# A change to a kernel

A Trainium2 kernel in raw Bass for eight cores. Each change is traced through the code before it is run; then its result is given, and at the end why.

## The inputs

From the reference program:

~~~python
kernel_name = 'mk_recurrent_d1_jaxref_2048_9c1908'
def setup_inputs(seed: int = 0):
    np.random.seed(seed)
    _w = jnp.asarray
    def _L0_attn_setup():
        import jax, jax.numpy as jnp
        import numpy as np
        B, T, FEATS, HEAD = (2, 2048, 2048, 16)
        DIM_HEAD = FEATS // HEAD
        EPS = float(jnp.finfo(jnp.float32).eps)
        def _rms_norm(u, g):
            return u * jax.lax.rsqrt(jnp.mean(u * u, axis=-1, keepdims=True) + EPS) * g
        key = jax.random.key(seed)
        kx, kw = jax.random.split(key)
        x = jax.random.normal(kx, (B, T, FEATS), dtype=jnp.float32)
        W = jax.random.normal(kw, (FEATS, FEATS), dtype=jnp.float32) / np.sqrt(FEATS)
        g1 = jnp.ones((DIM_HEAD,), dtype=jnp.float32)
        g2 = jnp.ones((DIM_HEAD,), dtype=jnp.float32)
        g3 = jnp.ones((DIM_HEAD,), dtype=jnp.float32)
        return {'x': x, 'W': W, 'g1': g1, 'g2': g2, 'g3': g3}
    _L0_attn_in = _L0_attn_setup()
    def _L0_ffn_setup():
        import jax, jax.numpy as jnp
        import numpy as np
        HIDDEN = 2048
        INTER = 8192
        B, S = (4, 1024)
        def _qmatmul(x, w_int8, scale):
            y = jnp.einsum('bsh,ho->bso', x, w_int8.astype(x.dtype))
            return y * scale
        key = jax.random.key(seed)
        ks = jax.random.split(key, 7)
        x = jax.random.normal(ks[0], (B, S, HIDDEN), dtype=jnp.float32)
        w_gate = jax.random.randint(ks[1], (HIDDEN, INTER), -128, 128, dtype=jnp.int32).astype(jnp.int8)
        w_up = jax.random.randint(ks[2], (HIDDEN, INTER), -128, 128, dtype=jnp.int32).astype(jnp.int8)
        w_down = jax.random.randint(ks[3], (INTER, HIDDEN), -128, 128, dtype=jnp.int32).astype(jnp.int8)
        s_gate = jax.random.uniform(ks[4], (INTER,), dtype=jnp.float32) * 0.02 + 0.001
        s_up = jax.random.uniform(ks[5], (INTER,), dtype=jnp.float32) * 0.02 + 0.001
        s_down = jax.random.uniform(ks[6], (HIDDEN,), dtype=jnp.float32) * 0.02 + 0.001
        return {'x': x, 'w_gate': w_gate, 'w_up': w_up, 'w_down': w_down, 's_gate': s_gate, 's_up': s_up, 's_down': s_down}
    _L0_ffn_in = _L0_ffn_setup()
    _d = {
        "L0_attn_x": _L0_attn_in["x"],
        "L0_attn_W": _L0_attn_in["W"],
        "L0_attn_g1": _L0_attn_in["g1"],
        "L0_attn_g2": _L0_attn_in["g2"],
        "L0_attn_g3": _L0_attn_in["g3"],
        "L0_ffn_w_gate": _L0_ffn_in["w_gate"],
        "L0_ffn_w_up": _L0_ffn_in["w_up"],
        "L0_ffn_w_down": _L0_ffn_in["w_down"],
        "L0_ffn_s_gate": _L0_ffn_in["s_gate"],
        "L0_ffn_s_up": _L0_ffn_in["s_up"],
        "L0_ffn_s_down": _L0_ffn_in["s_down"],
    }
    _x0 = _d["L0_attn_x"]
    _d["L0_attn_x"] = jax.random.normal(jax.random.fold_in(jax.random.key(seed), 1), (4, 2048, 2048), dtype=_x0.dtype)
    del _x0
    return _d
~~~

## The kernel

This version passes the check below. Parts that the changes do not touch are left out, as marked.

~~~python
import numpy as np
import ml_dtypes
import concourse.bass as bass
import concourse.mybir as mybir
from concourse.bass_utils import run_bass_kernel_spmd
from contextlib import ExitStack
F32 = mybir.dt.float32
BF16 = mybir.dt.bfloat16
I8 = mybir.dt.int8
AF = mybir.ActivationFunctionType
AX = mybir.AxisListType
ALU = mybir.AluOpType
KB = 1024
NTB = 16
NH = 16
NT = 2048
NC = 2048
# ... lines 18 to 25 stand in the diff
    "cs_done", "cs_copied", "s_all", "rs_set", "sel_set", "f_high", "f_set", "f_turned", "frow_set", "f_spread", "fbc_set", "z_set", "y_done", "y_set",
    "early_gate", "early_up", "early_tanh", "early_gated", "early_fused",
# ... lines 28 to 31 left out
def build():
    nc = bass.Bass("TRN2", target_bir_lowering=False)
    x_in = nc.dram_tensor("x_in", [NT, NC], F32, kind="ExternalInput")
# ... lines 35 to 39 left out
    wgu_in = nc.dram_tensor("wgu_in", [64, 128, 2, 16, 128], I8, kind="ExternalInput")
# ... lines 41 to 48 left out
    def sb(name, shape, dtype, off):
        return nc.alloc_sbuf_tensor_at(name, shape, dtype, offset=base + off)
    xnT_lo = sb("xnT_lo", [128, 16, 1024], BF16, 0)
    rn = sb("rn", [128, 16, 2048], BF16, 32 * KB)
    whT = sb("whT", [128, 16, 2048], BF16, 96 * KB)
    E = sb("E", [128, 24, 1024], BF16, 96 * KB)
    fuse_a = sb("fuse_a", [128, 4, 1024], BF16, 192 * KB)
# ... lines 56 to 61 stand in the diff
    sd_bc = sb("sd_bc", [128, 2048], F32, 0)
    xr_t = [sb(f"xr_t{i}", [128, 512], F32, 8 * KB + i * 2 * KB) for i in range(4)]
    s_sb = [sb(f"s_sb{i}", [128, 512], BF16, 16 * KB + i * KB) for i in range(4)]
    dsc = [sb(f"dsc{i}", [128, 512], F32, 20 * KB + i * 2 * KB) for i in range(2)]
# ... lines 66 to 79 stand in the diff
        (160, 164, 168, 172, 128, 132, 136, 140, 104))]
    w_sq = [sb(f"w_sq{i}", [128, 512], F32, 203 * KB + i * 2 * KB) for i in range(2)]
    s_stage = [sb(f"s_stage{i}", [128, 2048], BF16, 96 * KB + i * 4 * KB) for i in range(2)]
    sml = 200 * KB
    gv = sb("gv", [128, 4], F32, sml + 64)
    ln_part = [sb(f"ln_part{i}", [128, 4, 6], F32, sml + 640 + 128 * i) for i in range(2)]
# ... lines 86 to 88 left out
    S2 = [sb(f"S2_{i}", [128, 16], F32, sml + 320 + 64 * i) for i in range(2)]
# ... lines 90 to 94 left out
    eps = sb("eps", [128, 2], F32, sml + 32)
    rmsS = [sb(f"rmsS{i}", [128, 4], F32, sml + 896 + 32 * i) for i in range(2)]
    rsv = [sb(f"rsv{i}", [128, 8], F32, sml + 960 + 32 * i) for i in range(2)]
    sgv = sb("sgv", [128, 64], F32, sml + 1024)
    suv = sb("suv", [128, 64], F32, sml + 1280)
    ident = sb("ident", [128, 128], BF16, sml + 1536)
# ... lines 101 to 111 stand in the diff
        wd_ld = [ctx.enter_context(nc.semaphore(f"wd_in{i}")) for i in range(8)]
        xr_ld = [ctx.enter_context(nc.semaphore(f"xr_in{i}")) for i in range(4)]
# ... lines 114 to 118 left out
        UNITS = ([(tb, q) for q in range(4) for tb in range(4)]
                 + [(tb, q) for tb in range(4, 14) for q in range(4)]
# ... lines 121 to 132 stand in the diff
        def slot_of(s):
            if s < 16:
# ... lines 135 to 138 left out
        EARLY = 20
        Y_SLOT = (8, 9, 10, 11, 12, 13, 14, 15, 16, 17, 19, 20, 22, 23)
        FILL = (1, 1, 3, 1, 3, 3, 3, 3, 2, 2, 2, 2, 1, 1, 1, 1, 1, 1, 0, 0, 0, 0, 0, 0)
        FILL_0 = (3,) * 16 + (4,) + (2,) * 6 + (0,)
# ... lines 143 to 150 stand in the diff
            if blk < 4:
                return fuse_a[:, blk, :]
            if blk < 6:
# ... lines 154 to 162 stand in the diff
                return rn[:, 2 * min(fc, 7) + half, 1024:2048]
            return ws[fc - 7 if fc else 8][:, 1024 * half:1024 * (half + 1)]
        @block.tensor
        def pe(t):
# ... lines 167 to 187 stand in the diff
                for k in range(16):
                    if tb == 0 and k % 8 == 0:
                        t.wait_ge(wt_ld[2 * q + k // 8], 16)
                    lhsT = (xnT_lo[:, k, 128 * tb:128 * (tb + 1)] if tb < 8
                            else xnT_t[tb % 2][:, k, :])
                    mm = t.matmul(PS[:, pofs:pofs + 512], lhsT,
# ... lines 194 to 201 stand in the diff
                    t.wait_ge(sem["z_set"], 16 * h + row + 1)
                if m == 0:
                    t.wait_ge(sem["fbc_set"], h + 1)
                mm = t.matmul(PS[:, 3072 + 512 * n:3584 + 512 * n],
                              rn[:, h, 128 * row_block(row):128 * (row_block(row) + 1)],
                              E[:, e_slot(h, row), 512 * n:512 * (n + 1)],
# ... lines 208 to 231 stand in the diff
                              start=(k == 0), stop=(k == 15))
                if m == 15:
                    mm.then_inc(sem["early_gate"], 1)
                elif m == 31:
                    mm.then_inc(sem["early_up"], 1)
            def y_row(h, row):
                for n in range(2):
                    y_matmul(h, 2 * row + n)
            def turn_f(h):
                t.wait_ge(sem["f_set"], h + 1)
                t.wait_ge(sem["early_fused"], h + 2)
                t.matmul(PS[0:16, 2560:2688], f_hl[:, :], ident[:, :],
                         start=True, stop=True).then_inc(sem["f_turned"], 1)
            def spread_f(h):
                t.wait_ge(sem["frow_set"], h + 1)
                if h >= 1:
# ... lines 248 to 253 stand in the diff
                mm.then_inc(sem["f_spread"], 1)
            t.wait_ge(sem["consts_set"], 3)
            for h in range(NH):
                t.wait_ge(sem["rnTq_set"], h + 1)
                fill = 0
# ... lines 259 to 266 stand in the diff
                    for n in range(2):
                        mm = t.matmul(
                            PS[:, 1024 * (s % 2) + 512 * n:1024 * (s % 2) + 512 * (n + 1)],
# ... lines 270 to 272 left out
                    mm.then_inc(sem["att_done"], 1)
                    if h >= 1:
# ... lines 275 to 283 left out
                        if s in Y_SLOT:
                            y_row(h - 1, Y_SLOT.index(s))
                    else:
# ... lines 287 to 297 stand in the diff
                            mm.then_inc(sem["cs_done"], 1)
            t.wait_ge(sem["exp_done"], SLOTS * NH)
            y_row(NH - 2, 14)
            y_row(NH - 2, 15)
            for m in range(32):
                if m == 4:
                    turn_f(NH - 1)
                elif m == 12:
                    spread_f(NH - 1)
# ... lines 307 to 317 stand in the diff
                if tb == 1:
                    t.wait_ge(sem["early_fused"], EARLY)
                elif tb >= 2:
                    t.wait_ge(sem["s_staged"], tb - 1)
                for fc in WS_ORDER:
                    if tb == 0:
# ... lines 324 to 326 left out
                        if fc == 15:
                            t.wait_ge(sem["y_set"], NH)
                    lhsT = rn[:, fc, 128 * tb:128 * (tb + 1)]
                    for n in range(4):
                        mm = t.matmul(
                            PS[:, pofs + 512 * n:pofs + 512 * (n + 1)],
# ... lines 333 to 350 stand in the diff
                             start=(k == 0), stop=(k == 15))
                for k in range(16):
                    mm = t.matmul(PS[:, pg + 512:pg + 1024], w[:, 1, k, :],
                                  xnT_lo[:, k, 512 * half:512 * (half + 1)],
                                  start=(k == 0), stop=(k == 15))
                mm.then_inc(sem["gu_done"], 1)
            for oc in range(4):
                for q in range(12):
                    grp = 16 * oc + q
# ... lines 360 to 370 stand in the diff
                        if rt == 7:
                            mm.then_inc(sem["dn_group"], 1)
                for rt in range(8):
                    for q in range(12, 16):
                        grp = 16 * oc + q
# ... lines 376 to 384 stand in the diff
                        if q == 15:
                            mm.then_inc(sem["dn_done"], 1)
                        elif rt == 7:
                            mm.then_inc(sem["dn_group"], 1)
        @block.vector
        def dve(v):
            def gains():
                v.wait_ge(sem["small_in"], 112)
                v.tensor_mul(gv[:, 2:3], gv[:, 0:1], gv[:, 1:2]).then_inc(sem["gq_set"], 1)
                v.wait_ge(sem["gq_set"], 1)
                v.tensor_scalar_mul(gv[:, 2:3], gv[:, 2:3], 0.08838834764831843).then_inc(sem["gq_set"], 1)
# ... lines 396 to 403 left out
                v.tensor_scalar(shift[:, 0:1], shift[:, 0:1], -(128.0 ** 0.5), 64.0,
                                ALU.mult, ALU.add).then_inc(sem["shift_set"], 1)
                v.wait_ge(sem["shift_set"], 1)
                v.tensor_scalar_min(shift[:, 1:2], shift[:, 0:1], 0.0).then_inc(sem["shift_set"], 1)
                v.tensor_scalar_mul(hsg[:, :], sgv[:, 0:16], 0.5).then_inc(sem["gq_set"], 1)
# ... lines 409 to 418 stand in the diff
                v.bn_aggr(ln_mv[tb % 2][:, :], ln_part[tb % 2][:, :, :]).then_inc(sem["ln_mean"], 1)
# ... lines 420 to 425 stand in the diff
                             bass.AP(w_sq[i % 2], 0, [[512, 128], [128, 4], [1, 128]]),
                             axis=AX.X).then_inc(sem["w_red"], 1)
            def norm(i):
                tb, q = UNITS[i]
                v.wait_ge(sem["w_rs"], 2 * i + 2)
                v.tensor_tensor(
                    bass.AP(rn, 4 * q * 2048 + tb * 128, [[32768, 128], [2048, 4], [1, 128]]),
                    bass.AP(PS, unit_bank(i), [[4096, 128], [128, 4], [1, 128]]),
                    bass.AP(rsv[i % 2], 0, [[8, 128], [1, 4], [0, 128]]),
# ... lines 435 to 447 stand in the diff
                                    gv[:, 2:3]).then_inc(sem["rnTq_set"], 1)
            def row_sums(h):
                v.wait_ge(sem["exp_done"], SLOTS * (h + 1))
                v.wait_ge(sem["cs_copied"], h + 1)
                v.tensor_add(Sc[:, :], S1[h % 2][:, :], S2[h % 2][:, :]).then_inc(sem["s_all"], 1)
# ... lines 453 to 461 left out
            def rows_of_f(h):
# ... lines 463 to 465 left out
                v.tensor_copy(frow[:, :], PS[0:16, 2560:2688]).then_inc(sem["frow_set"], 1)
            def keep_f(h):
# ... lines 468 to 470 left out
                v.tensor_copy(f_bc[:, :], PS[:, 3072:4096]).then_inc(sem["fbc_set"], 1)
            def scale_row(h, row):
# ... lines 473 to 475 left out
                v.scalar_tensor_tensor(
                    E[:, e_slot(h, row), :], f_bc[:, :], rS[h % 2][:, rb:rb + 1],
                    E[:, e_slot(h, row), :], ALU.add, ALU.mult).then_inc(sem["z_set"], 1)
            def result(h):
# ... lines 480 to 503 stand in the diff
                            ALU.add).then_inc(sem["sel_set"], 1)
            for h in range(NH):
# ... lines 506 to 522 left out
                if h >= 1:
# ... lines 524 to 526 left out
                    for row in range(12, 15):
                        scale_row(h - 1, row)
                else:
# ... lines 530 to 536 stand in the diff
                    early_product(1)
            row_sums(NH - 1)
            result(NH - 2)
            rows_of_f(NH - 1)
# ... lines 541 to 550 stand in the diff
            result(NH - 1)
            for tb in range(8):
                v.wait_ge(sem["s_done"], tb + 1)
                if tb >= 2:
# ... lines 555 to 566 stand in the diff
                    fuse_at(blk)[:, 512 * half:512 * (half + 1)], PS[:, pu:pu + 512],
                    suv[:, blk:blk + 1], silu_t[u % 2][:, :],
                    ALU.mult, ALU.mult).then_inc(sem["fuse_set"], 1)
            v.wait_ge(sem["sd_in"], 16)
            def scale_bank(i):
                oc, rt = divmod(i, 8)
# ... lines 573 to 579 stand in the diff
                v.wait_ge(sem["dn_silu"], i + 1)
                v.wait_ge(sb_ld[i % 4], 16 * (i // 4 + 1))
                v.tensor_tensor(dsc[i % 2][:, :], dsl[i % 2][:, :], s_sb[i % 4][:, :],
                                ALU.mult).then_inc(sem["dn_gated"], 1)
# ... lines 584 to 587 left out
                v.tensor_tensor(outs_t[i % 2][:, :], dsc[i % 2][:, :], xr_t[i % 4][:, :],
                                ALU.add).then_inc(sem["dn_out"], 1)
# ... lines 590 to 596 left out
        def act(s):
# ... lines 598 to 602 left out
            s.dma_start(out=gr2[:, :], in_=bass.AP(g2_in, 0, [[0, 128], [1, 128]])).then_inc(sem["small_in"], 16)
# ... lines 604 to 609 stand in the diff
                s.activation(sc[:, 0:1], mv[:, 1:2], AF.Ln, bias=eps[:, 0:1],
                             scale=1.0).then_inc(sem["ln_rstd"], 1)
                s.wait_ge(sem["ln_rstd"], 3 * tb + 1)
                s.activation(sc[:, 0:1], sc[:, 0:1], AF.Exp, bias=0.0,
                             scale=-0.5).then_inc(sem["ln_rstd"], 1)
                s.wait_ge(sem["ln_rstd"], 3 * tb + 2)
# ... lines 616 to 624 stand in the diff
                if i >= 2:
                    s.wait_ge(sem["rn_set"], i - 1)
                s.activation(rsv[i % 2][:, 0:4], rmsS[i % 2][:, :], AF.Ln, bias=eps[:, 1:2],
                             scale=1.0).then_inc(sem["w_rs"], 1)
                s.wait_ge(sem["w_rs"], 2 * i + 1)
# ... lines 630 to 665 stand in the diff
                for sl in range(SLOTS):
# ... lines 667 to 669 left out
                    if first:
                        dst, total = scores, S2[h % 2][:, rb:rb + 1]
                    else:
                        dst, total = E[:, e_slot(h, (rb + 8) % 16), :], S1[h % 2][:, rb:rb + 1]
                    s.activation(dst, scores, AF.Exp, bias=shift[:, 1:2], scale=1.0,
                                 accum_out=total).then_inc(sem["exp_done"], 1)
                    if h == 0 and sl in (6, 16):
# ... lines 677 to 687 stand in the diff
                s.activation(silu_t[u % 2][:, :], PS[:, pg:pg + 512], AF.Silu,
                             bias=0.0, scale=sgv[:, blk:blk + 1]).then_inc(sem["silu_set"], 1)
            for i in range(32):
# ... lines 691 to 693 left out
                s.activation(dsl[i % 2][:, :], dsc[i % 2][:, :], AF.Silu,
# ... lines 695 to 709 stand in the diff
            turn(0)
            for h in range(1, NH):
# ... lines 712 to 714 left out
            for tb in range(8):
                y.wait_ge(sem["s_staged"], tb + 1)
                y.dma_start(out=s_dram[128 * tb:128 * (tb + 1), :],
# ... lines 718 to 724 stand in the diff
                oc, rt = divmod(i, 8)
# ... lines 726 to 733 left out
            for i in range(32):
                oc, rt = divmod(i, 8)
# ... lines 736 to 743 left out
        def pool(g):
# ... lines 745 to 751 stand in the diff
                    g.wait_ge(wt_ld[i - 3], 16)
                g.dma_start(out=whT[:, 8 * kh:8 * kh + 8, 512 * q:512 * (q + 1)],
                            in_=wt_in[1024 * kh:1024 * (kh + 1),
                                      512 * q:512 * (q + 1)].rearrange(
                                "(k p) c -> p k c", k=8)).then_inc(wt_ld[i], 16)
            def load_wgu(blk):
                if blk >= 2:
                    g.wait_ge(wgu_ld[wgu_place(blk)], 16 * (wgu_loads(blk) - 1))
                g.dma_start(out=wgu[wgu_place(blk)][:, :, :, :],
                            in_=wgu_in[blk, :, :, :, :]).then_inc(wgu_ld[wgu_place(blk)], 16)
            def load_ws(fc):
                for half in range(2):
# ... lines 764 to 781 stand in the diff
            g.wait_ge(sem["y_done"], NH - 1)
# ... lines 783 to 802 stand in the diff
                    if seen % 16 == 0:
                        g.wait_ge(sem["dn_done"], seen // 2)
                    g.wait_ge(wd_ld[grp % 8], 16 * (grp // 8))
                g.dma_start(out=wdb[grp % 8][:, :, :],
                            in_=wd_in[grp, :, :, :]).then_inc(wd_ld[grp % 8], 16)
# ... lines 808 to 847 left out
        in_maps.append(dict(common, x_in=xc))
# ... lines 849 to 855 left out
~~~

## The check

Each version is built for the chip and then run in the instruction-level simulator with its race detector on. The run must end, and the outputs must be finite and agree with the reference within bounds. A version can fail by a data race, a semaphore race, a deadlock, NaN or inf, wrong values, a read of memory that it has not written, or a refusal by the build. The simulator fills memory that was never written with NaN and refuses most reads of bytes that still belong to an earlier tile.

## Change 1, to the kernel above

~~~diff
--- before.py
+++ after.py
@@ -18,8 +18,9 @@
 ITOT = 8192
 SEMAPHORES = (
     "ident_in", "small_in", "consts_set", "gq_set",
-    "x_in0", "x_in1", "x_in2",
-    "ln_part", "ln_mean", "ln_set", "ln_rstd", "xn_set", "xn_turned", "xnT_set",
+    "x_in0", "x_in1", "x_in2", "x_in3", "x_in4", "xT_in0", "xT_in1",
+    "first_in0", "first_in1", "first_gate", "first_up", "first_tanh", "first_gated", "first_fused",
+    "ln_part", "ln_mean", "ln_set", "ln_rstd", "xn_set", "xn_turned", "xnT_set", "xnT_copied",
     "w_done", "w_sq", "w_red", "w_rs", "rn_set",
     "shift_max", "shift_set",
     "rnT_in0", "rnT_in1", "rnTq_set", "att_done", "exp_done",
@@ -56,6 +57,9 @@
     fuse_b = sb("fuse_b", [128, 2, 1024], BF16, 203 * KB)
     fuse_c = sb("fuse_c", [128, 2, 1024], BF16, 156 * KB)
     fuse_d = sb("fuse_d", [128, 56, 1024], BF16, 32 * KB)
+    fuse_e = sb("fuse_e", [128, 1024], BF16, 150 * KB)
+    wgu_first = [sb(f"wgu_first{i}", [128, 2, 16, 128], BF16, 80 * KB + i * 8 * KB)
+                 for i in range(2)]
     wgu = [sb(f"wgu{i}", [128, 2, 16, 128], BF16, 160 * KB + i * 8 * KB) for i in range(4)]
     wdb = [sb(f"wdb{i}", [128, 4, 512], BF16, 160 * KB + i * 4 * KB) for i in range(8)]
     silu_t = [sb(f"silu_t{i}", [128, 512], F32, 144 * KB + 2 * KB * i) for i in range(2)]
@@ -66,14 +70,13 @@
     dsl = [sb(f"dsl{i}", [128, 512], F32, 24 * KB + i * 2 * KB) for i in range(2)]
     outs_t = [sb(f"outs_t{i}", [128, 512], F32, 28 * KB + i * 2 * KB) for i in range(2)]
     x_t = [sb(f"x_t{i}", [128, 2048], F32, o)
-           for i, o in enumerate((160 * KB, 168 * KB, 192 * KB))]
+           for i, o in enumerate((160 * KB, 168 * KB, 192 * KB, 32 * KB))]
     xn_t = [sb(f"xn_t{i}", [128, 2048], BF16, 176 * KB + i * 4 * KB) for i in range(2)]
     xnT_t = [sb(f"xnT_t{i}", [128, 16, 128], BF16, 184 * KB + i * 4 * KB) for i in range(2)]
     rnT = [sb(f"rnT{i}", [128, 16, 128], BF16, 160 * KB + i * 4 * KB) for i in range(2)]
     rnTq = [sb(f"rnTq{i}", [128, 16, 128], BF16, 168 * KB + i * 4 * KB) for i in range(2)]
     f_bc = sb("f_bc", [128, 1024], F32, 144 * KB)
     sel = sb("sel", [16, 8, 128], BF16, 148 * KB)
-    frow = sb("frow", [16, 128], BF16, 150 * KB)
     early_e = sb("early_e", [128, 512], F32, 152 * KB)
     early_g = sb("early_g", [128, 512], F32, 154 * KB)
     ws = [sb(f"ws{i}", [128, 2048], BF16, o * KB) for i, o in enumerate(
@@ -101,11 +104,13 @@
     gr1 = sb("gr1", [128, 128], F32, sml + 1792)
     hsg = sb("hsg", [128, 16], F32, sml + 2816)
     hgu = sb("hgu", [128, 16], F32, sml + 2976)
+    frow = sb("frow", [16, 128], BF16, sml + 1792)
     gr2 = sb("gr2", [128, 128], F32, sml + 2304)
     with ExitStack() as ctx:
         PS = ctx.enter_context(nc.psum_tensor("PS", [128, 4096], F32))
         sem = {n: ctx.enter_context(nc.semaphore(n)) for n in SEMAPHORES}
-        x_ld = [sem["x_in0"], sem["x_in1"], sem["x_in2"]]
+        x_ld = [sem["x_in0"], sem["x_in1"], sem["x_in2"], sem["x_in3"]]
+        xT_ld = [sem["xT_in0"], sem["xT_in1"]]
         wt_ld = [ctx.enter_context(nc.semaphore(f"wt_in{i}")) for i in range(8)]
         ws_ld = [ctx.enter_context(nc.semaphore(f"ws_in{i}")) for i in range(16)]
         wgu_ld = [ctx.enter_context(nc.semaphore(f"wgu_in{i}")) for i in range(4)]
@@ -121,12 +126,14 @@
                  + [(14, 0), (14, 1), (15, 0), (15, 1), (14, 2), (14, 3), (15, 2), (15, 3)])
         def unit_bank(i):
             return 512 * ((i + 2) % 6)
-        def turned_behind(i):
-            if 12 <= i < 56:
-                return ((4 + (i - 12) // 4, (i - 12) % 4),)
-            if i in (56, 57):
-                return ((15, 2 * (i - 56)), (15, 2 * (i - 56) + 1))
-            return ()
+        def x_place(tb):
+            return tb if tb < 4 else tb % 2
+        def x_landed(tb):
+            return 16 if tb < 4 else 16 * ((tb - 4) // 2 + 2)
+        def last_unit(tb):
+            return max(i for i, (tile, q) in enumerate(UNITS) if tile == tb)
+        def turn_bank(tb, grp):
+            return (2 + 4 * (tb % 2) + grp) % 8
         SLOTS = 24
         def row_block(row):
             return (row + 8) % 16
@@ -143,8 +150,11 @@
         SUMS = {17: (0,), 18: (1, 2), 19: (3,), 20: (4,), 21: (5, 6), 22: (7,)}
         def unit_in(h):
             return h + 1
+        def U(e):
+            return (1, 3)[e] if e < 2 else e + 2
+        LATE = EARLY + 2
         def wgu_place(blk):
-            return 2 + blk % 2 if blk < 10 else (blk - 8) % 4
+            return 2 + blk % 2 if blk < 11 else blk % 4
         def wgu_loads(blk):
             return sum(wgu_place(b) == wgu_place(blk) for b in range(blk + 1))
         def fuse_at(blk):
@@ -154,9 +164,17 @@
                 return fuse_b[:, blk - 4, :]
             if blk < 8:
                 return fuse_c[:, blk - 6, :]
-            return fuse_d[:, (1, 3, 0, 2)[blk - 8] if blk < 12 else blk - 8, :]
-        def early_bank(u):
-            return 512 * {1: 6, 17: 0, 18: 2}.get(u, 4)
+            if blk == 10:
+                return fuse_e[:, :]
+            return fuse_d[:, {8: 1, 9: 3, 11: 0, 12: 2}.get(blk, blk - 9), :]
+        def early_bank(e):
+            return 512 * {0: 6, 17: 0, 18: 2}.get(e, 4)
+        def sums_at(h):
+            return 2048 if h else 3072
+        def late_bank(u):
+            return 1024 * ((u - LATE) % 4)
+        def down_bank(rt):
+            return 512 * ((rt + 4) % 8)
         WS_ORDER = tuple(range(1, 16)) + (0,)
         def ws_half(fc, half):
             if 1 <= fc < 7 or fc == 15:
@@ -167,21 +185,34 @@
             t.wait_ge(sem["ident_in"], 16)
             def turn_xn(tb, grp):
                 t.wait_ge(sem["xn_set"], tb + 1)
-                if 4 * tb + grp >= 2:
-                    t.wait_ge(sem["xnT_set"], 4 * tb + grp - 1)
-                bank = 6 + grp % 2
+                if tb >= 2:
+                    t.wait_ge(sem["xnT_set"], 4 * (tb - 2) + grp + 1)
+                ofs = 512 * turn_bank(tb, grp)
                 for kk in range(4):
                     k = grp * 4 + kk
                     mm = t.matmul(
-                        PS[:, bank * 512 + kk * 128: bank * 512 + (kk + 1) * 128],
+                        PS[:, ofs + kk * 128:ofs + (kk + 1) * 128],
                         xn_t[tb % 2][:, 128 * k:128 * (k + 1)], ident[:, :],
                         start=True, stop=True)
                 mm.then_inc(sem["xn_turned"], 1)
             for tb in range(4):
                 for grp in range(4):
                     turn_xn(tb, grp)
+            t.wait_ge(sem["xnT_set"], 12)
+            t.wait_ge(sem["xnT_copied"], 4)
+            for b in range(2):
+                t.wait_ge(sem[f"first_in{b}"], 16)
+                for up in range(2):
+                    ofs = 512 * ((6 + 2 * b + up) % 8)
+                    for k in range(16):
+                        mm = t.matmul(PS[:, ofs:ofs + 512], wgu_first[b][:, up, k, :],
+                                      xnT_lo[:, k, 0:512], start=(k == 0), stop=(k == 15))
+                    mm.then_inc(sem["first_up" if up else "first_gate"], 1)
             for i, (tb, q) in enumerate(UNITS):
-                t.wait_ge(sem["xnT_set"], 4 * tb + 4)
+                if tb >= 4:
+                    t.wait_ge(xT_ld[tb % 2], 16 * ((tb - 4) // 2 + 1))
+                if i in (4, 5):
+                    t.wait_ge(sem["first_fused"], 2)
                 if i >= 6:
                     t.wait_ge(sem["rn_set"], i - 5)
                 pofs = unit_bank(i)
@@ -194,8 +225,6 @@
                                   whT[:, k, 512 * q:512 * (q + 1)],
                                   start=(k == 0), stop=(k == 15))
                 mm.then_inc(sem["w_done"], 1)
-                for tile, grp in turned_behind(i):
-                    turn_xn(tile, grp)
             def y_matmul(h, m):
                 row, n = divmod(m, 2)
                 if n == 0:
@@ -208,24 +237,26 @@
                               start=(row == 0), stop=(row == 15))
                 if m == 31:
                     mm.then_inc(sem["y_done"], 1)
-            def early_matmul(u, m):
-                blk, half = divmod(u, 2)
+            def early_matmul(e, m):
+                blk, half = divmod(U(e), 2)
                 up, k = divmod(m, 16)
-                pofs = early_bank(u) + 512 * up
+                pofs = early_bank(e) + 512 * up
                 if m == 0:
                     t.wait_ge(wgu_ld[wgu_place(blk)], 16 * wgu_loads(blk))
-                    if u == 0:
+                    if e == 0:
+                        t.wait_ge(sem["first_fused"], 2)
+                    elif e == 1:
                         t.wait_ge(sem["rn_set"], 64)
-                    elif u == 1:
-                        t.wait_ge(sem["xnT_set"], 64)
-                    elif u <= 16:
-                        t.wait_ge(sem["cs_copied"], u - 1)
-                    elif u == 19:
+                    elif e == 2:
+                        t.wait_ge(sem["early_gated"], 2)
+                    elif e <= 16:
+                        t.wait_ge(sem["cs_copied"], e - 1)
+                    elif e == 19:
                         t.wait_ge(sem["cs_copied"], NH)
                 elif m == 16:
-                    if 2 <= u <= 16:
-                        t.wait_ge(sem["frow_set"], u - 1)
-                    elif u == 19:
+                    if 2 <= e <= 16:
+                        t.wait_ge(sem["frow_set"], e - 1)
+                    elif e == 19:
                         t.wait_ge(sem["frow_set"], NH)
                 mm = t.matmul(PS[:, pofs:pofs + 512], wgu[wgu_place(blk)][:, up, k, :],
                               xnT_lo[:, k, 512 * half:512 * (half + 1)],
@@ -248,6 +279,7 @@
                     t.wait_ge(sem["y_set"], h)
                 else:
                     t.wait_ge(sem["sel_set"], 1)
+                    t.wait_ge(sem["cs_copied"], 1)
                 for jb in range(8):
                     mm = t.matmul(PS[:, 3072 + 128 * jb:3072 + 128 * (jb + 1)], sel[:, jb, :],
                                   frow[:, :], start=True, stop=True)
@@ -259,8 +291,6 @@
                 for s in range(SLOTS):
                     if h == 0 and s < 2:
                         t.wait_ge(sem["rn_set"], 60 + 2 * s)
-                    if h == 0 and s == 17:
-                        t.wait_ge(sem["rn_set"], 64)
                     if SLOTS * h + s >= 2:
                         t.wait_ge(sem["exp_done"], SLOTS * h + s - 1)
                     rb, first = slot_of(s)
@@ -287,11 +317,13 @@
                         for m in range(fill, fill + FILL_0[s]):
                             early_matmul(m // 32, m % 32)
                         fill += FILL_0[s]
-                    if s == 17:
-                        t.wait_ge(sem["early_gated"], unit_in(h) + 1 if h >= 1 else 1)
+                    if s == 17 and h >= 1:
+                        t.wait_ge(sem["early_gated"], unit_in(h) + 1)
+                    elif s == 17:
+                        t.wait_ge(sem["early_fused"], 1)
                     for jb in SUMS.get(s, ()):
                         for row in range(8):
-                            mm = t.matmul(PS[:, 2048 + jb:2049 + jb],
+                            mm = t.matmul(PS[:, sums_at(h) + jb:sums_at(h) + jb + 1],
                                           E[:, e_slot(h, row), 128 * jb:128 * (jb + 1)],
                                           ones_c[:, :], start=(row == 0), stop=(row == 7))
                         if jb == 7:
@@ -307,11 +339,11 @@
                 early_matmul(17, m)
             for row in range(2):
                 y_row(NH - 1, row)
-            for u in (18, 19):
+            for e in (18, 19):
                 for m in range(32):
-                    early_matmul(u, m)
+                    early_matmul(e, m)
                     if m % 8 == 7:
-                        y_row(NH - 1, 2 + 4 * (u - 18) + m // 8)
+                        y_row(NH - 1, 2 + 4 * (e - 18) + m // 8)
             t.wait_ge(sem["early_fused"], EARLY - 1)
             for tb in range(8):
                 pofs = (tb % 2) * 2048
@@ -333,18 +365,18 @@
                             lhsT, ws_half(fc, n // 2)[:, 512 * (n % 2):512 * (n % 2 + 1)],
                             start=(fc == 1), stop=(fc == 0))
                 mm.then_inc(sem["s_done"], 1)
-            for u in range(EARLY, 128):
+            for u in range(LATE, 128):
                 blk, half = divmod(u, 2)
-                pg = (u % 4) * 1024
+                pg = late_bank(u)
                 w = wgu[wgu_place(blk)]
                 if half == 0:
                     t.wait_ge(wgu_ld[wgu_place(blk)], 16 * wgu_loads(blk))
-                if u == EARLY:
+                if u == LATE:
                     t.wait_ge(sem["s_staged"], 7)
-                elif u == EARLY + 2:
+                elif u == LATE + 2:
                     t.wait_ge(sem["s_staged"], 8)
-                elif u >= EARLY + 4:
-                    t.wait_ge(sem["fuse_set"], u - EARLY - 3)
+                elif u >= LATE + 4:
+                    t.wait_ge(sem["fuse_set"], u - LATE - 3)
                 for k in range(16):
                     t.matmul(PS[:, pg:pg + 512], w[:, 0, k, :],
                              xnT_lo[:, k, 512 * half:512 * (half + 1)],
@@ -360,11 +392,11 @@
                     t.wait_ge(wd_ld[grp % 8], 16 * (grp // 8 + 1))
                     for rt in range(8):
                         if grp == 0:
-                            t.wait_ge(sem["fuse_set"], 125 - EARLY + rt // 2)
+                            t.wait_ge(sem["fuse_set"], 125 - LATE + rt // 2)
                         elif q == 0:
                             t.wait_ge(sem["dn_scaled"], 8 * (oc - 1) + rt + 1)
                         for u in range(4):
-                            mm = t.matmul(PS[:, 512 * rt:512 * (rt + 1)],
+                            mm = t.matmul(PS[:, down_bank(rt):down_bank(rt) + 512],
                                           fuse_at(4 * q + u)[:, 128 * rt:128 * (rt + 1)],
                                           wdb[grp % 8][:, u, :],
                                           start=(q == 0 and u == 0), stop=False)
@@ -376,9 +408,9 @@
                         if rt == 0:
                             t.wait_ge(wd_ld[grp % 8], 16 * (grp // 8 + 1))
                             if grp == 15:
-                                t.wait_ge(sem["fuse_set"], 128 - EARLY)
+                                t.wait_ge(sem["fuse_set"], 128 - LATE)
                         for u in range(4):
-                            mm = t.matmul(PS[:, 512 * rt:512 * (rt + 1)],
+                            mm = t.matmul(PS[:, down_bank(rt):down_bank(rt) + 512],
                                           fuse_at(4 * q + u)[:, 128 * rt:128 * (rt + 1)],
                                           wdb[grp % 8][:, u, :],
                                           start=False, stop=(q == 15 and u == 3))
@@ -409,10 +441,13 @@
                 v.wait_ge(sem["gq_set"], 3)
                 v.tensor_mul(hgu[:, :], hsg[:, :], suv[:, 0:16]).then_inc(sem["gq_set"], 1)
             def stats(tb):
-                v.wait_ge(x_ld[tb % 3], 16 * (tb // 3 + 1))
                 for c in range(4):
+                    if c == 0:
+                        v.wait_ge(x_ld[x_place(tb)], x_landed(tb))
+                    elif tb == 0 and c == 2:
+                        v.wait_ge(sem["x_in4"], 16)
                     v.bn_stats(ln_part[tb % 2][:, c, :],
-                               x_t[tb % 3][:, 512 * c:512 * (c + 1)]).then_inc(sem["ln_part"], 1)
+                               x_t[x_place(tb)][:, 512 * c:512 * (c + 1)]).then_inc(sem["ln_part"], 1)
                 v.wait_ge(sem["ln_part"], 4 * tb + 4)
                 if tb >= 2:
                     v.wait_ge(sem["xn_set"], tb - 1)
@@ -420,6 +455,27 @@
                 v.wait_ge(sem["ln_mean"], tb + 1)
                 v.tensor_scalar_mul(ln_mv[tb % 2][:, 0:1], ln_mv[tb % 2][:, 0:1],
                                     -1.0).then_inc(sem["ln_set"], 1)
+            def copy_xnT(tb, grp):
+                ofs = 512 * turn_bank(tb, grp)
+                v.wait_ge(sem["xn_turned"], 4 * tb + grp + 1)
+                v.tensor_copy(xnT_lo[:, 4 * grp:4 * (grp + 1), 128 * tb:128 * (tb + 1)],
+                              PS[:, ofs:ofs + 512]).then_inc(sem["xnT_set"], 1)
+            def first_gate(b):
+                ofs = 512 * ((6 + 2 * b) % 8)
+                v.wait_ge(sem["first_tanh"], b + 1)
+                if b:
+                    v.wait_ge(sem["first_fused"], b)
+                v.scalar_tensor_tensor(
+                    w_sq[1][:, :], w_sq[0][:, :], 1.0, PS[:, ofs:ofs + 512],
+                    ALU.add, ALU.mult).then_inc(sem["first_gated"], 1)
+            def first_product(b):
+                ofs = 512 * ((7 + 2 * b) % 8)
+                v.wait_ge(sem["first_gated"], b + 1)
+                v.wait_ge(sem["first_up"], b + 1)
+                v.scalar_tensor_tensor(
+                    fuse_at(b)[:, 0:512], PS[:, ofs:ofs + 512],
+                    hgu[:, b:b + 1], w_sq[1][:, :],
+                    ALU.mult, ALU.mult).then_inc(sem["first_fused"], 1)
             def sums(i):
                 v.wait_ge(sem["w_sq"], i + 1)
                 v.reduce_sum(rmsS[i % 2][:, :],
@@ -435,13 +491,15 @@
                     ALU.mult).then_inc(sem["rn_set"], 1)
             for tb in range(4):
                 stats(tb)
+            for tb in (0, 1):
+                for grp in range(4):
+                    copy_xnT(tb, grp)
+            for grp in range(4):
+                copy_xnT(3, grp)
             gains()
-            for i in range(64):
-                sums(i)
-                if i >= 1:
-                    norm(i - 1)
-                if i % 4 == 3 and 7 <= i < 55:
-                    stats((i - 7) // 4 + 4)
+            for b in range(2):
+                first_gate(b)
+                first_product(b)
             def turned_and_scaled(h):
                 v.wait_ge(rnT_ld[h % 2], 16 * (h // 2 + 1))
                 v.tensor_scalar_mul(rnTq[h % 2][:, :, :], rnT[h % 2][:, :, :],
@@ -480,24 +538,31 @@
                 v.wait_ge(sem["y_done"], h + 1)
                 v.tensor_scalar_mul(rn[:, h, 0:1024], PS[:, 3072:4096],
                                     gv[:, 3:4]).then_inc(sem["y_set"], 1)
-            def early_gate(u):
-                pofs = early_bank(u)
-                v.wait_ge(sem["early_tanh"], u + 1)
-                if u >= 1:
-                    v.wait_ge(sem["early_fused"], u)
+            def early_gate(e):
+                pofs = early_bank(e)
+                v.wait_ge(sem["early_tanh"], e + 1)
+                if e >= 1:
+                    v.wait_ge(sem["early_fused"], e)
                 v.scalar_tensor_tensor(
                     early_g[:, :], early_e[:, :], 1.0, PS[:, pofs:pofs + 512],
                     ALU.add, ALU.mult).then_inc(sem["early_gated"], 1)
-            def early_product(u):
-                blk, half = divmod(u, 2)
-                pofs = early_bank(u) + 512
-                v.wait_ge(sem["early_gated"], u + 1)
-                v.wait_ge(sem["early_up"], u + 1)
+            def early_product(e):
+                blk, half = divmod(U(e), 2)
+                pofs = early_bank(e) + 512
+                v.wait_ge(sem["early_gated"], e + 1)
+                v.wait_ge(sem["early_up"], e + 1)
                 v.scalar_tensor_tensor(
                     fuse_at(blk)[:, 512 * half:512 * (half + 1)], PS[:, pofs:pofs + 512],
                     hgu[:, blk:blk + 1], early_g[:, :],
                     ALU.mult, ALU.mult).then_inc(sem["early_fused"], 1)
-            turned_and_scaled(0)
+            for i in range(64):
+                sums(i)
+                if i >= 1:
+                    norm(i - 1)
+                if i % 4 == 3 and 7 <= i < 55:
+                    stats((i - 7) // 4 + 4)
+                if i == 62:
+                    turned_and_scaled(0)
             norm(63)
             v.tensor_tensor(sel[:, :, :], bass.AP(ident, 0, [[128, 16], [1, 8], [0, 128]]),
                             bass.AP(ident, 8, [[128, 16], [1, 8], [0, 128]]),
@@ -530,7 +595,7 @@
                     early_product(0)
                     early_gate(1)
                 v.wait_ge(sem["cs_done"], h + 1)
-                v.tensor_copy(S2[h % 2][:, 0:8], PS[:, 2048:2056]).then_inc(sem["cs_copied"], 1)
+                v.tensor_copy(S2[h % 2][:, 0:8], PS[:, sums_at(h):sums_at(h) + 8]).then_inc(sem["cs_copied"], 1)
                 if h >= 1:
                     scale_row(h - 1, 15)
                 else:
@@ -541,10 +606,10 @@
             keep_f(NH - 1)
             for row in range(2):
                 scale_row(NH - 1, row)
-            for u in (17, 18, 19):
-                early_gate(u)
-                early_product(u)
-                for row in range(4 * (u - 17) + 2, 4 * (u - 16) + 2):
+            for e in (17, 18, 19):
+                early_gate(e)
+                early_product(e)
+                for row in range(4 * (e - 17) + 2, 4 * (e - 16) + 2):
                     scale_row(NH - 1, row)
             for row in range(14, 16):
                 scale_row(NH - 1, row)
@@ -555,12 +620,12 @@
                     v.wait_ge(s_st[tb % 2], 16 * (tb // 2))
                 v.tensor_copy(s_stage[tb % 2][:, :],
                               PS[:, (tb % 2) * 2048:(tb % 2) * 2048 + 2048]).then_inc(sem["s_staged"], 1)
-            for u in range(EARLY, 128):
+            for u in range(LATE, 128):
                 blk, half = divmod(u, 2)
-                pu = (u % 4) * 1024 + 512
-                v.wait_ge(sem["gu_done"], u - EARLY + 1)
-                v.wait_ge(sem["silu_set"], u - EARLY + 1)
-                if u == 80:
+                pu = late_bank(u) + 512
+                v.wait_ge(sem["gu_done"], u - LATE + 1)
+                v.wait_ge(sem["silu_set"], u - LATE + 1)
+                if u == 82:
                     v.wait_ge(s_st[0], 64)
                     v.wait_ge(s_st[1], 64)
                 v.scalar_tensor_tensor(
@@ -573,7 +638,7 @@
                 v.wait_ge(sem["dn_done"], i + 1)
                 if i >= 2:
                     v.wait_ge(sem["dn_out"], i - 1)
-                v.tensor_tensor(dsc[i % 2][:, :], PS[:, 512 * rt:512 * (rt + 1)],
+                v.tensor_tensor(dsc[i % 2][:, :], PS[:, down_bank(rt):down_bank(rt) + 512],
                                 sd_bc[:, 512 * oc:512 * (oc + 1)],
                                 ALU.mult).then_inc(sem["dn_scaled"], 1)
             def gate_and_add(i):
@@ -604,6 +669,7 @@
             s.dma_start(out=sgv[:, :], in_=sg_in.ap()).then_inc(sem["small_in"], 16)
             s.dma_start(out=suv[:, :], in_=su_in.ap()).then_inc(sem["small_in"], 16)
             s.wait_ge(sem["consts_set"], 3)
+            s.activation(rsv[0][:, 4:5], eps[:, 0:1], AF.Ln, bias=0.0, scale=1.0)
             def normalize(tb):
                 mv, sc = ln_mv[tb % 2], ln_sb[tb % 2]
                 s.wait_ge(sem["ln_set"], tb + 1)
@@ -616,9 +682,11 @@
                 s.activation(sc[:, 1:2], mv[:, 0:1], AF.Identity, bias=0.0,
                              scale=sc[:, 0:1]).then_inc(sem["ln_rstd"], 1)
                 s.wait_ge(sem["ln_rstd"], 3 * tb + 3)
-                if tb >= 2:
+                if 2 <= tb < 6:
                     s.wait_ge(sem["xn_turned"], 4 * (tb - 1))
-                s.activation(xn_t[tb % 2][:, :], x_t[tb % 3][:, :], AF.Identity,
+                elif tb >= 6:
+                    s.wait_ge(xT_ld[tb % 2], 16 * ((tb - 6) // 2 + 1))
+                s.activation(xn_t[tb % 2][:, :], x_t[x_place(tb)][:, :], AF.Identity,
                              bias=sc[:, 1:2], scale=sc[:, 0:1]).then_inc(sem["xn_set"], 1)
             def root(i):
                 s.wait_ge(sem["w_red"], i + 1)
@@ -630,36 +698,42 @@
                 s.activation(rsv[i % 2][:, 0:4], rsv[i % 2][:, 0:4], AF.Exp, bias=0.0,
                              scale=-0.5).then_inc(sem["w_rs"], 1)
             def copy_xnT(tb, grp):
-                bank = 6 + grp % 2
+                ofs = 512 * turn_bank(tb, grp)
                 s.wait_ge(sem["xn_turned"], 4 * tb + grp + 1)
-                dst = (xnT_lo[:, 4 * grp:4 * (grp + 1), 128 * tb:128 * (tb + 1)] if tb < 8
-                       else xnT_t[tb % 2][:, 4 * grp:4 * (grp + 1), :])
-                s.copy(dst, PS[:, bank * 512:(bank + 1) * 512]).then_inc(sem["xnT_set"], 1)
+                s.copy(xnT_lo[:, 4 * grp:4 * (grp + 1), 128 * tb:128 * (tb + 1)],
+                       PS[:, ofs:ofs + 512]).then_inc(sem["xnT_copied"], 1)
             for tb in range(4):
                 normalize(tb)
-                for grp in range(4):
-                    copy_xnT(tb, grp)
+            for grp in range(4):
+                copy_xnT(2, grp)
+            s.wait_ge(sem["gq_set"], 4)
+            for b in range(2):
+                ofs = 512 * ((6 + 2 * b) % 8)
+                s.wait_ge(sem["first_gate"], b + 1)
+                if b:
+                    s.wait_ge(sem["first_gated"], b)
+                s.activation(w_sq[0][:, :], PS[:, ofs:ofs + 512], AF.Tanh, bias=0.0,
+                             scale=hsg[:, b:b + 1]).then_inc(sem["first_tanh"], 1)
             for i in range(64):
                 pofs = unit_bank(i)
                 s.wait_ge(sem["w_done"], i + 1)
                 if i >= 2:
                     s.wait_ge(sem["w_red"], i - 1)
+                else:
+                    s.wait_ge(sem["first_fused"], 2)
                 s.activation(w_sq[i % 2][:, :], PS[:, pofs:pofs + 512], AF.Square,
                              bias=0.0, scale=128.0 ** -0.5).then_inc(sem["w_sq"], 1)
-                for tile, grp in turned_behind(i):
-                    copy_xnT(tile, grp)
                 if i >= 1:
                     root(i - 1)
                 if i % 4 == 1 and 9 <= i < 57:
                     normalize((i - 9) // 4 + 4)
             root(63)
             s.wait_ge(sem["shift_set"], 2)
-            s.wait_ge(sem["gq_set"], 4)
-            def early_tanh(u):
-                blk, pofs = u // 2, early_bank(u)
-                s.wait_ge(sem["early_gate"], u + 1)
-                if u >= 1:
-                    s.wait_ge(sem["early_gated"], u)
+            def early_tanh(e):
+                blk, pofs = U(e) // 2, early_bank(e)
+                s.wait_ge(sem["early_gate"], e + 1)
+                if e >= 1:
+                    s.wait_ge(sem["early_gated"], e)
                 s.activation(early_e[:, :], PS[:, pofs:pofs + 512], AF.Tanh, bias=0.0,
                              scale=hsg[:, blk:blk + 1]).then_inc(sem["early_tanh"], 1)
             for h in range(NH):
@@ -677,11 +751,11 @@
                         early_tanh(sl // 10)
                     elif h >= 1 and sl == 7:
                         early_tanh(unit_in(h))
-            for u in range(17, EARLY):
-                early_tanh(u)
-            for u in range(EARLY, 128):
-                blk, i = u // 2, u - EARLY
-                pg = (u % 4) * 1024
+            for e in range(17, EARLY):
+                early_tanh(e)
+            for u in range(LATE, 128):
+                blk, i = u // 2, u - LATE
+                pg = late_bank(u)
                 s.wait_ge(sem["gu_done"], i + 1)
                 if i >= 2:
                     s.wait_ge(sem["fuse_set"], i - 1)
@@ -695,15 +769,29 @@
                              bias=0.0, scale=1.0).then_inc(sem["dn_silu"], 1)
         @block.sync
         def sp_queue(y):
-            for tb in range(NTB):
-                if tb >= 3:
-                    y.wait_ge(sem["xn_set"], tb - 2)
-                if 4 <= tb < 7:
-                    y.wait_ge(wt_ld[(4, 6, 7)[tb - 4]], 16)
-                y.dma_start(out=x_t[tb % 3][:, :],
-                            in_=x_in[128 * tb:128 * (tb + 1), :]).then_inc(x_ld[tb % 3], 16)
+            def load_x(tb):
+                y.dma_start(out=x_t[x_place(tb)][:, :],
+                            in_=x_in[128 * tb:128 * (tb + 1), :]).then_inc(x_ld[x_place(tb)], 16)
+            y.dma_start(out=x_t[0][:, 0:1024], in_=x_in[0:128, 0:1024]).then_inc(x_ld[0], 16)
+            y.dma_start(out=x_t[0][:, 1024:2048],
+                        in_=x_in[0:128, 1024:2048]).then_inc(sem["x_in4"], 16)
+            for tb in range(1, 4):
+                load_x(tb)
+            y.wait_ge(sem["xn_set"], 2)
+            for tb in (4, 5):
+                y.wait_ge(wt_ld[(4, 6)[tb - 4]], 16)
+                load_x(tb)
+            for tb in range(4, NTB):
+                y.wait_ge(sem["xn_set"], tb + 1)
+                if tb >= 10:
+                    y.wait_ge(sem["w_done"], last_unit(tb - 2) + 1)
+                y.dma_start_transpose(
+                    out=(xnT_lo[:, :, 128 * tb:128 * (tb + 1)] if tb < 8
+                         else xnT_t[tb % 2][:, :, :]),
+                    in_=xn_t[tb % 2][:, :]).then_inc(xT_ld[tb % 2], 16)
+                if tb + 2 < NTB:
+                    load_x(tb + 2)
             y.wait_ge(sem["rn_set"], 59)
-            y.wait_ge(sem["xn_set"], NTB)
             def turn(h):
                 y.dma_start_transpose(
                     out=rnT[h % 2][:, :, :], in_=rn[:, h, :]).then_inc(rnT_ld[h % 2], 16)
@@ -718,7 +806,7 @@
                             in_=s_stage[tb % 2][:, :]).then_inc(s_st[tb % 2], 16)
             y.wait_ge(s_st[0], 64)
             y.wait_ge(s_st[1], 64)
-            y.wait_ge(sem["gu_done"], 128 - EARLY)
+            y.wait_ge(sem["gu_done"], 128 - LATE)
             y.dma_start(out=sd_bc[:, :],
                         in_=bass.AP(sd_in, 0, [[0, 128], [1, 2048]])).then_inc(sem["sd_in"], 16)
             def load_x_and_s(i):
@@ -745,7 +833,10 @@
             g.memset(eps[:, 0:1], 1e-5).then_inc(sem["consts_set"], 1)
             g.memset(eps[:, 1:2], 1.1920928955078125e-07).then_inc(sem["consts_set"], 1)
             g.memset(ones_c[:, :], 1.0).then_inc(sem["consts_set"], 1)
-            g.wait_ge(x_ld[1], 16)
+            g.wait_ge(x_ld[2], 16)
+            for b in range(2):
+                g.dma_start(out=wgu_first[b][:, :, :, :],
+                            in_=wgu_in[b, :, :, :, :]).then_inc(sem[f"first_in{b}"], 16)
             for i in range(8):
                 q, kh = divmod(i, 2)
                 if i >= 3:
@@ -764,18 +855,20 @@
                     g.dma_start(out=ws_half(fc, half),
                                 in_=ws_in[128 * fc:128 * (fc + 1),
                                           1024 * half:1024 * (half + 1)]).then_inc(ws_ld[fc], 16)
-            g.wait_ge(sem["xn_turned"], 64)
+            g.wait_ge(xT_ld[1], 96)
             load_wgu(0)
             g.wait_ge(sem["att_done"], 1)
             load_wgu(1)
+            g.wait_ge(sem["early_up"], 1)
+            load_wgu(2)
             for i in range(7):
                 g.wait_ge(sem["early_up"], 2 * i + 2)
-                load_wgu(i + 2)
+                load_wgu(i + 3)
                 g.wait_ge(sem["y_set"], 2 * i + 2)
                 if i >= 1:
                     load_ws(i)
             g.wait_ge(sem["early_up"], 16)
-            load_wgu(9)
+            load_wgu(10)
             g.wait_ge(sem["att_done"], SLOTS * NH)
             for fc in range(7, 11):
                 load_ws(fc)
@@ -783,20 +876,18 @@
             for fc in range(11, 15):
                 load_ws(fc)
             g.wait_ge(sem["early_up"], 18)
-            load_wgu(10)
-            g.wait_ge(sem["early_up"], EARLY)
             load_wgu(11)
             g.wait_ge(sem["y_done"], NH)
             load_ws(15)
             load_ws(0)
             g.wait_ge(sem["s_done"], 8)
             for blk in range(12, 64):
-                if blk >= 14:
-                    g.wait_ge(sem["gu_done"], 2 * (blk - 13))
+                if blk >= 15:
+                    g.wait_ge(sem["gu_done"], 2 * (blk - 14))
                 load_wgu(blk)
             for grp in range(64):
                 if grp < 8:
-                    g.wait_ge(sem["gu_done"], 2 * (51 + grp // 2))
+                    g.wait_ge(sem["gu_done"], 2 * (50 + grp // 2))
                 else:
                     seen = grp - 7
                     g.wait_ge(sem["dn_group"], seen - seen // 16)
~~~

### Trace

1. Hunks in order.
 - Semaphores: adds `x_in3`, `x_in4`, `xT_in0/1`, the `first_*` set and `xnT_copied`.
 - SBUF: `fuse_e` at 150 KB, `wgu_first` at 80–96 KB, `x_t[3]` at 32 KB, `frow` moved to sml+1792.
 - Helpers: `x_place`, `turn_bank`, `U`, `LATE`, `wgu_place`, `fuse_at`, `early_bank`, `sums_at`, `late_bank`, `down_bank`.
 - PE: turns tiles 0–3 only, adds two "first" products, and takes tiles 4–15 from DMA transposes.
 - DVE and ACT: split the turned copies, add the first products, and move `turned_and_scaled(0)` to i == 62.
 - SP: loads x, then issues one transpose per tile 4–15.
 - Pool: loads `wgu_first` early, waits `xT_ld[1]` before `load_wgu(0)`, and loads one block sooner.

2. Turns of tiles 0–3. `turn_bank` gives banks 2–5 for even tiles and 6,7,0,1 for odd ones. DVE copies tiles 0, 1, 3 (12 increments of `xnT_set`) and ACT copies tile 2 (4 of `xnT_copied`). Tile 2 group g waits `xnT_set` ≥ g+1, which is tile 0 group g. Tile 3 waits 5+g, which is tile 1 group g. DVE reaches its copies after `stats(3)`, which needs `xn_set` 2, and that needs no copy. No cycle.

3. First products. The gates and ups use banks 6,7 then 0,1, last held by tile 3, which counts 9–12 of `xnT_set` cover. Units 0–3 use banks 2–5; bank 2–5 reads by ACT end at `xnT_copied` 4. Units 4,5 use banks 0,1 and wait `first_fused` 2.
 `w_sq[0]` is rewritten at b=1 after `first_gated` 1, and `w_sq[1]` after `first_fused` 1. `Square` at i<2 waits `first_fused` 2. `hgu` is read after `first_tanh`, which follows ACT's `gq_set` 4, so the DVE write is ordered.

4. Bytes of the early buffers. `wgu_first` lies over rn heads 12–15, first written by `norm(12)`, whose unit follows those matmuls on PE. `x_t[3]` lies over heads 0,1, written by `norm(0)` after `w_rs`, behind `normalize(3)`. `fuse_a` lies over `x_t[2]`, now only tile 2, whose readers precede the first product. `frow` takes 256 bytes of `gr1`, whose visible uses belong to setup; the lines of `gains` that would read it are left out.

5. Early units. U gives 1, 3, 4, …, 21; the first products give 0 and 2, so every unit below LATE=22 is computed once. e=0 uses banks 6,7 after `first_fused` 2; e=1 uses banks 4,5 after `rn_set` 64. Head 0 sums go to bank 6 after `early_fused` 1, and `spread_f(0)` waits `cs_copied` 1. e=2 waits `early_gated` 2 for bank 4 and `frow_set` 1 for bank 5. FILL_0 sums to 64; the gate of e=1 (m=47) ends at s=15, before ACT's sl=16. No deadlock.

6. Weight slots. Block 2 (place 2) loads after `early_up` 1, where e=0 ends block 0. In the loop, `early_up` 2i+2 ends block i+1 and block i+3 goes to the same place. Block 10 follows `early_up` 16, block 11 `early_up` 18. Block 15 waits `gu_done` 2, which is block 11. `wdb` group 0 waits 100 = 121−22+1, the end of block 60 in place 0. Consistent.

7. Late banks. u=22 uses banks 0,1 after `s_staged` 7 (tile 6 held banks 0–3); u=24 uses 4,5 after 8. u=124 uses banks 4,5, and `down_bank(0)` is bank 4 with `fuse_set` 103 = 124−21. rt=4 is bank 0 with 105, which is u=126. `fuse_d[32]` is block 41, u=82, matching the moved wait. `fuse_e` (150–152 KB) meets no later printed writer.

8. SP queue. `x_landed(4)`=32, `x_landed(6)`=48; each reload follows the earlier tile's `xn_set`. Transposes share `xT_ld[tb%2]`: tile tb+2 needs `xn_set` tb+3, and `normalize(tb+2)` waits for the transpose of tb, so two in flight never share a semaphore. `xnT_t` reuse waits `w_done`. All transposes are on the SP queue, and the Trainium skill's DMA page names the corruption only between two streams. The transpose into `xnT_lo` has a strided middle dim; each run is 256 bytes at a 256-byte offset. The skill does not forbid it.

9. `turned_and_scaled(0)` at i=62 waits for `turn(0)`, which needs `rn_set` 59; 62 are set. `rnT` and `rnTq` overlay `x_t[0]` and `x_t[1]`; SP has seen `xn_set` 16 by its tile 15 step, so the dropped `xn_set` NTB wait is covered.

10. Who still reads `xn_t` at `load_wgu(0)`? `wgu_place(0)`=2, bytes 176–184 KB: both `xn_t[0]` (176–180) and `xn_t[1]` (180–184). The passing wait was `xn_turned` 64, which covered both. Now it is `g.wait_ge(xT_ld[1], 96)`: six odd transposes, the last being tile 15, reading `xn_t[1]`.
 The transpose of tile 14 reads `xn_t[0]` and raises `xT_ld[0]` to 96. Pool never waits on that.

11. Is there an indirect order? SP issues tile 15 after `xn_set` 16 and `w_done` `last_unit(13)+1` = 56. `normalize(15)` waits `xT_ld[1]` 80, which is tile 13. Unit 55 is tile 13. The first consumer of `xT_ld[0]` 96 is PE unit 56, and neither `w_done` 56 nor `xn_set` 16 needs it. So no semaphore chain runs from tile 14's completion to Pool's write.
 What remains is queue order on SP. The DMA page says completion is not FIFO per issuing engine, although a semaphore write does follow earlier writes of the same SDMA engine. Equal shapes probably use equal engines, so the chip may order them in effect; a detector that goes by semaphores does not.

12. `load_wgu(1)` writes 184–192 KB (`xnT_t`) after `att_done` 1, behind all units; closed.

13. Ranking. Bank, slot and count arithmetic closes everywhere. One access has no semaphore order: Pool's cast load of block 0 into 176–180 KB against the transpose of tile 14 reading `xn_t[0]`. In time tile 14 is issued about four units before tile 15, so values would be right; the hazard would be reported as a data race, unless transfers of one queue count as ordered. The forecast is a data race, with real doubt.

Verdict before the run: it fails with a data race (chance of passing: 44 in 100).

### Result

The version passed the check. It also gave the right result on a Trainium2 chip.

## Why change 1 passed

A near version failed with a semaphore race:

~~~text
SemaphoreRace: PE (I-236) waits for semaphore $111 first_in >= 16, which can be met by Pool (I-15609) (incremented it to 16) and also by Pool (I-15610) (incremented it to 32): on hardware the wait may pass after either.
~~~

From that version to this one:

~~~diff
--- before.py
+++ after.py
@@ -20,5 +20,5 @@
     "ident_in", "small_in", "consts_set", "gq_set",
     "x_in0", "x_in1", "x_in2", "x_in3", "x_in4", "xT_in0", "xT_in1",
-    "first_in", "first_gate", "first_up", "first_tanh", "first_gated", "first_fused",
+    "first_in0", "first_in1", "first_gate", "first_up", "first_tanh", "first_gated", "first_fused",
     "ln_part", "ln_mean", "ln_set", "ln_rstd", "xn_set", "xn_turned", "xnT_set", "xnT_copied",
     "w_done", "w_sq", "w_red", "w_rs", "rn_set",
@@ -202,5 +202,5 @@
             t.wait_ge(sem["xnT_copied"], 4)
             for b in range(2):
-                t.wait_ge(sem["first_in"], 16 * (b + 1))
+                t.wait_ge(sem[f"first_in{b}"], 16)
                 for up in range(2):
                     ofs = 512 * ((6 + 2 * b + up) % 8)
@@ -442,6 +442,4 @@
                 v.tensor_mul(hgu[:, :], hsg[:, :], suv[:, 0:16]).then_inc(sem["gq_set"], 1)
             def stats(tb):
-                if tb >= 2:
-                    v.wait_ge(sem["xn_set"], tb - 1)
                 for c in range(4):
                     if c == 0:
@@ -452,4 +450,6 @@
                                x_t[x_place(tb)][:, 512 * c:512 * (c + 1)]).then_inc(sem["ln_part"], 1)
                 v.wait_ge(sem["ln_part"], 4 * tb + 4)
+                if tb >= 2:
+                    v.wait_ge(sem["xn_set"], tb - 1)
                 v.bn_aggr(ln_mv[tb % 2][:, :], ln_part[tb % 2][:, :, :]).then_inc(sem["ln_mean"], 1)
                 v.wait_ge(sem["ln_mean"], tb + 1)
@@ -837,5 +837,5 @@
             for b in range(2):
                 g.dma_start(out=wgu_first[b][:, :, :, :],
-                            in_=wgu_in[b, :, :, :, :]).then_inc(sem["first_in"], 16)
+                            in_=wgu_in[b, :, :, :, :]).then_inc(sem[f"first_in{b}"], 16)
             for i in range(8):
                 q, kh = divmod(i, 2)
~~~

The easiest place to break was the pair of early weight loads on Pool. Both are issued with no wait between them, and PE must know which one has landed. The lines that keep it right are `then_inc(sem[f"first_in{b}"], 16)` on Pool and `t.wait_ge(sem[f"first_in{b}"], 16)` on PE: each semaphore receives a single transfer's 16, so the full count has only one source.

The near version put both loads on `first_in` and waited for 16, then 32. Its message names the first of those waits: PE's wait (I-236) could be met by Pool (I-15609) or by Pool (I-15610). The other hunk only moves the `xn_set` wait in `stats` behind the `bn_stats` calls and does not touch `first_in`. The rule is the message's and also the DMA page's, which asks for one semaphore per in-flight slot because two transfers' engine counts can mix.

The other tight place is `g.wait_ge(xT_ld[1], 96)` before `load_wgu(0)`, which overwrites `xn_t[0]`, tile 14's transpose source. The hazard there is a write after a read. The DMA page says that when a later descriptor of one queue of one engine completes, an earlier one has finished reading. Tiles 14 and 15 are transposed on the SP queue with equal shapes, so tile 15's full count likely covers tile 14's read. The pass shows no report there, but does not show how the detector orders it.

The trace in hindsight. Step 11 went wrong, and the forecast of step 13 with it. Step 10 is true: it saw that `g.wait_ge(xT_ld[1], 96)` leaves `xT_ld[0]` unwaited. Step 11 then took "completion is not FIFO per issuing engine" as leaving the old read open, and assumed, unchecked, that the detector goes by semaphores alone. It weighed only the page's words on completion and earlier writes, and did not ask what a read needs. Pool's write must follow only tile 14's read of `xn_t[0]`, and the same DMA page guarantees earlier reads within one engine's queue. Both transposes come from `y.dma_start_transpose` with a `[128, 2048]` source and an `xnT_t` destination, so the same split over engines was likely, as step 11 itself granted before it set the point aside.

No step asked about `first_in0` and `first_in1`. Step 4 treated only the bytes of `wgu_first` and step 3 only the products, so the line whose near variant failed was left unexamined. The bank and count sums in steps 5 to 7 hold on a recount.

To carry over. When a change adds several transfers in flight at once, check that each increment a counted wait does not count is ordered after that wait or after the increments it counts. When a wait covers only the later of two equal transfers on one HWDGE queue, ask whether both are split over the same SDMA engines and whether the wait takes the later one's full count.
